# A change to a kernel

A Trainium2 kernel in Tile. Each change is traced through the code before it is run; then its result is given, and at the end why.

## The inputs

From the reference program:

~~~python
kernel_name = 'mk_recurrent_d1_jaxref_r2_9a3359'
_drawn_inputs = setup_inputs
def setup_inputs(seed: int=0):
    np.random.seed(seed)
    _w = jnp.asarray
    def _L0_attn_setup():
        import jax, jax.numpy as jnp
        import numpy as np
        D_MODEL = 512
        N_HEADS = 16
        D_K = D_MODEL // N_HEADS
        WINDOW = 256
        NEG_INF = -1e+30
        key = jax.random.key(seed)
        ks = jax.random.split(key, 9)
        d = D_MODEL
        scale = 0.02
        return {'x': jax.random.normal(ks[0], (1, 1024, d), dtype=jnp.float32), 'Wq': jax.random.normal(ks[1], (d, d), dtype=jnp.float32) * scale, 'bq': jax.random.normal(ks[2], (d,), dtype=jnp.float32) * scale, 'Wk': jax.random.normal(ks[3], (d, d), dtype=jnp.float32) * scale, 'bk': jax.random.normal(ks[4], (d,), dtype=jnp.float32) * scale, 'Wv': jax.random.normal(ks[5], (d, d), dtype=jnp.float32) * scale, 'bv': jax.random.normal(ks[6], (d,), dtype=jnp.float32) * scale, 'Wo': jax.random.normal(ks[7], (d, d), dtype=jnp.float32) * scale, 'bo': jax.random.normal(ks[8], (d,), dtype=jnp.float32) * scale}
    _L0_attn_in = _L0_attn_setup()
    def _L0_ffn_setup():
        import jax, jax.numpy as jnp
        import numpy as np
        MAX_VAL = 100.0
        key = jax.random.key(seed)
        k1, k2, k3 = jax.random.split(key, 3)
        B, S, D_IN, D_OUT = (4, 4096, 512, 512)
        x = jax.random.normal(k1, (B, S, D_IN), dtype=jnp.float32)
        weights = jax.random.normal(k2, (D_OUT, D_IN), dtype=jnp.float32)
        scale = jnp.ones((D_OUT,), dtype=jnp.float32)
        bias = jax.random.normal(k3, (D_OUT,), dtype=jnp.float32)
        return {'x': x, 'weights': weights, 'scale': scale, 'bias': bias}
    _L0_ffn_in = _L0_ffn_setup()
    _d = {'L0_attn_x': _L0_attn_in['x'], 'L0_attn_Wq': _L0_attn_in['Wq'], 'L0_attn_bq': _L0_attn_in['bq'], 'L0_attn_Wk': _L0_attn_in['Wk'], 'L0_attn_bk': _L0_attn_in['bk'], 'L0_attn_Wv': _L0_attn_in['Wv'], 'L0_attn_bv': _L0_attn_in['bv'], 'L0_attn_Wo': _L0_attn_in['Wo'], 'L0_attn_bo': _L0_attn_in['bo'], 'L0_ffn_weights': _L0_ffn_in['weights'], 'L0_ffn_scale': _L0_ffn_in['scale'], 'L0_ffn_bias': _L0_ffn_in['bias']}
    _x0 = _d['L0_attn_x']
    _d['L0_attn_x'] = jax.random.normal(jax.random.fold_in(jax.random.key(seed), 1), (8, 1024, 512), dtype=_x0.dtype)
    del _x0
    return _d
def setup_inputs(seed=0):
    import zlib
    import numpy as np
    out = dict(_drawn_inputs(seed))
    spreads = {'L0_ffn_scale': (1.0, 0.2)}
    factors = {'L0_attn_bq': 22.212, 'L0_attn_bk': 64.0, 'L0_ffn_bias': 3.253}
    for name, (base, spread) in spreads.items():
        noise = np.random.default_rng([zlib.crc32(name.encode()), seed]).standard_normal(out[name].shape)
        drawn = base * np.exp(spread * noise) if base else spread * noise
        out[name] = jnp.asarray(drawn.astype(out[name].dtype))
    for name, factor in factors.items():
        out[name] = (out[name] * factor).astype(out[name].dtype)
    return out
~~~

## The kernel

This version passes the check below.

~~~python
import math
from contextlib import ExitStack
import concourse.bass as bass
import concourse.tile as tile
from concourse import mybir
from concourse.masks import make_identity
from concourse._compat import with_exitstack
F32 = mybir.dt.float32
BF16 = mybir.dt.bfloat16
AF = mybir.ActivationFunctionType
ALU = mybir.AluOpType
AX = mybir.AxisListType
P = 128
B = 8
L = 1024
D = 512
H = 16
DK = D // H
WINDOW = 256
NT = L // P
NC = D // P
NH = P // DK
HALF = 512
EPS = 1e-5
MAX_VAL = 100.0
MASKED = -1e30
LOWEST = -3.0e38
SCALE = 1.0 / math.sqrt(DK)
NW = L // WINDOW
MT = P // NW
assert MT == 32 and DK == 32 and NW == 4
S_QUADS = [
    [(4, 0, 512)],
    [(5, 0, 512)],
    [(6, 0, 512)],
    [(7, 0, 512)],
    [(7, 512, 1024)],
    [(4, 512, 640), (6, 512, 896)],
    [(5, 512, 768), (1, 0, 256)],
    [(3, 0, 512)],
    [(0, 0, 128), (2, 0, 384)],
]
T_QUADS = [
    [(1, 0, 0)],
    [(1, 1, 0)],
    [(1, 2, 0)],
    [(1, 3, 0)],
    [(1, 4, 0)],
    [(1, 5, 128), (1, 7, 384)],
    [(1, 6, 256), (0, 2, 256)],
    [(0, 0, 0)],
    [(0, 1, 128), (0, 3, 384)],
]
NQ = len(T_QUADS)
assert NQ == len(S_QUADS)
FIRST = {1: 0, 0: 6}
LAST = {1: 6, 0: 8}
TOTAL = {1: 0, 0: 7}
@with_exitstack
def tile_gated_window_attention(
    ctx: ExitStack,
    tc: tile.TileContext,
    x: bass.AP,
    wq: bass.AP,
    bq: bass.AP,
    wk: bass.AP,
    bk: bass.AP,
    wv: bass.AP,
    bv: bass.AP,
    wo: bass.AP,
    bo: bass.AP,
    fw: bass.AP,
    fscale: bass.AP,
    fbias: bass.AP,
    out: bass.AP,
):
    nc = tc.nc
    PSUM = bass.MemoryType.PSUM
    def pool(name, bufs, **kw):
        return ctx.enter_context(tc.tile_pool(name=name, bufs=bufs, **kw))
    const = pool("const", 1)
    xpool = pool("xpool", 4)
    xres = pool("xres", 2)
    seq = pool("seq", 2)
    vpool = pool("vpool", 16)
    qk = pool("qk", 3)
    heads = pool("heads", 4)
    probs = pool("probs", 2)
    total = pool("total", 1)
    tmp = pool("tmp", 7)
    parts = pool("parts", 1)
    rows_p = pool("rows", 2)
    small = pool("small", 4)
    spill = pool("spill", 2, space=bass.MemoryType.DRAM)
    ps_q = pool("ps_q", 1, space=PSUM)
    ps_a = pool("ps_a", 2, space=PSUM)
    ps_t = pool("ps_t", 2, space=PSUM)
    def head_rows(h):
        return slice(h * DK, (h + 1) * DK)
    def bank(name, dtype=F32, n=512):
        return ps_t.tile([P, n], dtype, tag="bank", name=name)
    def temp(name):
        return tmp.tile([P, D], F32, tag="tmp", name=name)
    def tokens(a, b, it):
        return a[b].rearrange("(w m) d -> m w d", w=NW)[it * MT : (it + 1) * MT]
    xt = {}
    def load_x(b, it):
        where, tag = (vpool, "v") if (b, it // 4) == (0, 1) else (xpool, "x")
        t = where.tile([P, D], F32, tag=tag, name=f"x_{b}_{it}")
        nc.sync.dma_start(t, tokens(x, b, it))
        xt[b, it] = t
    staged = {}
    def fetch_weight(name, src, tiles, queue):
        staged[name] = [t[:, o, :] for t in tiles for o in range(t.shape[1])]
        n = D // len(tiles)
        for i, t in enumerate(tiles):
            queue.dma_start(t, src[i * n : (i + 1) * n, :].rearrange("(o p) d -> p o d", p=P))
    def chunks(where, tag, name):
        t = where.tile([P, NC, D], F32, tag=tag, name=name)
        return [t[:, 0:2, :], t[:, 2:4, :]]
    for it in range(4):
        load_x(0, it)
    fetch_weight("wk", wk, chunks(probs, "p", "wk_st"), nc.scalar)
    bq_c = const.tile([P, NC], F32, name="bq_c")
    bk_c = const.tile([P, NC], F32, name="bk_c")
    bv_c = const.tile([P, NC], F32, name="bv_c")
    with nc.allow_non_contiguous_dma(reason="three 2 KiB bias vectors, once"):
        for t, src in ((bq_c, bq), (bk_c, bk), (bv_c, bv)):
            nc.scalar.dma_start(t, src.rearrange("(c p) -> p c", p=P))
    for it in range(4, NT):
        load_x(0, it)
    fetch_weight("wq", wq, chunks(probs, "p", "wq_st"), nc.sync)
    fetch_weight("wv", wv, chunks(total, "total1", "wv_st"), nc.sync)
    fetch_weight("fw", fw, chunks(total, "total0", "fw_st"), nc.sync)
    rows = {}
    for name, src in (("fscale", fscale), ("fbias", fbias), ("bo", bo)):
        t = const.tile([P, D], F32, name=f"{name}_r")
        nc.sync.dma_start(t, src.partition_broadcast(P))
        rows[name] = t
    fetch_weight(
        "wo", wo,
        [heads.tile([P, 1, D], F32, tag="a0", name=f"wo_st_{o}") for o in range(NC)], nc.sync,
    )
    ident = const.tile([P, P], F32, name="ident")
    make_identity(nc, ident)
    identb = const.tile([P, P], BF16, name="identb")
    nc.vector.tensor_copy(identb, ident)
    neg_half = const.tile([P, 4], F32, name="neg_half")
    nc.gpsimd.memset(neg_half, -0.5)
    ones = const.tile([P, DK], F32, name="ones")
    nc.gpsimd.memset(ones, 1.0)
    neg1 = const.tile([P, P], BF16, name="neg1")
    nc.gpsimd.memset(neg1, -1.0)
    after = const.tile([P, P], BF16, name="after")
    place_of = const.tile([P, P], BF16, name="place_of")
    stage = const.tile([P, P], F32, name="stage")
    nc.gpsimd.memset(after, 0.0)
    nc.gpsimd.memset(stage, 0.0)
    for h in range(NH):
        nc.vector.tensor_copy(
            stage[h * MT : (h + 1) * MT, :].rearrange("r (m w) -> r m w", w=NW),
            ident[h * MT : (h + 1) * MT, h * MT : (h + 1) * MT].unsqueeze(2).to_broadcast([MT, MT, NW]),
        )
        own = after[h * MT : (h + 1) * MT, :].rearrange("r (m w) -> r m w", w=NW)
        nc.gpsimd.affine_select(
            out=own, in_=own, compare_op=ALU.is_ge, fill=MASKED, base=0,
            pattern=[[-1, MT], [0, NW]], channel_multiplier=1,
        )
    nc.vector.tensor_copy(place_of, stage)
    wT = {}
    copies = [0]
    def evacuate(dst, src):
        copies[0] += 1
        if copies[0] % 2:
            nc.vector.tensor_copy(dst, src)
        else:
            nc.scalar.copy(dst, src)
    def turn_weight(name):
        def turn(c):
            if c == 0:
                wT[name] = const.tile(
                    [P, NC, D], BF16 if name == "fw" else F32, name=f"{name}T"
                )
            dst = wT[name]
            ps = bank(f"{name}T_{c}")
            for o in range(NC):
                nc.tensor.transpose(
                    ps[:, o * P : (o + 1) * P], staged[name][o][:, c * P : (c + 1) * P], ident
                )
            if name == "fw":
                sg = temp(f"sign_{c}")
                nc.vector.tensor_scalar(sg, ps, 0.0, 2.0, ALU.is_ge, ALU.mult)
                nc.vector.tensor_scalar(dst[:, c, :], sg, -1.0, None, ALU.add)
            elif name == "wo":
                nc.vector.tensor_scalar(dst[:, c, :], ps, 0.5, None, ALU.mult)
            else:
                evacuate(dst[:, c, :], ps)
        return [lambda c=c: turn(c) for c in range(NC)]
    xnT = {}
    def norm_work(b, half):
        its = range(4 * half, 4 * half + 4)
        mv, rstd, shift_by, xn = {}, {}, {}, {}
        def stats(i, it):
            if i == 0:
                mv[0] = small.tile([P, 4, 2], F32, tag="mv", name=f"mv_{b}_{half}")
            st = small.tile([P, 6], F32, tag="st", name=f"st_{b}_{it}")
            nc.vector.bn_stats(st, xt[b, it])
            nc.vector.bn_aggr(mv[0][:, i, :], st)
        def scale():
            rstd[0] = small.tile([P, 4], F32, tag="rstd", name=f"rstd_{b}_{half}")
            nc.vector.tensor_scalar(rstd[0], mv[0][:, :, 1], EPS, None, ALU.add)
            nc.gpsimd.tensor_tensor(rstd[0], rstd[0], neg_half, ALU.pow)
            if b == 0:
                return
            shift_by[0] = small.tile([P, 4], F32, tag="nmr", name=f"nmr_{b}_{half}")
            nc.gpsimd.tensor_tensor(shift_by[0], mv[0][:, :, 0], rstd[0], ALU.mult)
            nc.gpsimd.tensor_scalar(shift_by[0], shift_by[0], -1.0, None, ALU.mult)
        def normalise(i, it):
            xn[it] = temp(f"xn_{b}_{it}")
            if b == 0:
                nc.vector.tensor_scalar(
                    xn[it], xt.pop((b, it)), mv[0][:, i, 0:1], rstd[0][:, i : i + 1],
                    ALU.subtract, ALU.mult,
                )
                return
            nc.scalar.activation(
                xn[it], xt.pop((b, it)), AF.Identity,
                bias=shift_by[0][:, i : i + 1], scale=rstd[0][:, i : i + 1],
            )
        def turn(i, it):
            if (b, half) not in xnT:
                xnT[b, half] = seq.tile([P, NC, HALF], F32, tag="xnT", name=f"xnT_{b}_{half}")
            ps = bank(f"xnT_ps_{b}_{it}")
            x = xn.pop(it)
            for c in range(NC):
                nc.tensor.transpose(ps[:, c * P : (c + 1) * P], x[:, c * P : (c + 1) * P], ident)
            nc.scalar.copy(
                xnT[b, half][:, :, i * P : (i + 1) * P], ps.rearrange("p (c t) -> p c t", c=NC)
            )
        return (
            [lambda i=i, it=it: stats(i, it) for i, it in enumerate(its)],
            scale,
            [lambda i=i, it=it: normalise(i, it) for i, it in enumerate(its)],
            [lambda i=i, it=it: turn(i, it) for i, it in enumerate(its)],
        )
    def xn_cols(b, it):
        return xnT[b, it // 4][:, :, (it % 4) * P : (it % 4 + 1) * P]
    vt, qt, kt, gd = {}, {}, {}, {}
    def product(name, pairs, cost, after):
        hold = []
        def chunk(i, n, pair):
            if i == 0:
                hold.append(bank(name))
            lhsT, rhs = pair()
            for q in range(NH):
                cols = head_rows(q)
                nc.tensor.matmul(
                    hold[0][cols, :], lhsT=lhsT[:, cols], rhs=rhs,
                    start=(i == 0), stop=(i == n - 1), skip_group_check=True,
                )
            if i == n - 1:
                after(hold[0])
        n = len(pairs)
        return [(cost, lambda i=i, pair=pair: chunk(i, n, pair)) for i, pair in enumerate(pairs)]
    def values_work(b, it):
        def after(ps):
            vt[b, it] = vpool.tile([P, D], F32, tag="v", name=f"v_{b}_{it}")
            nc.scalar.copy(vt[b, it], ps)
        return product(
            f"v_ps_{b}_{it}",
            [(lambda c=c: (xn_cols(b, it)[:, c, :], wT["wv"][:, c, :])) for c in range(NC)],
            0.86,
            after,
        )
    def heads_work(b, g, half, which):
        w, bias, into = {"q": ("wq", bq_c, qt), "k": ("wk", bk_c, kt)}[which]
        def after(ps):
            if (b, g) not in into:
                into[b, g] = qk.tile([P, L], F32, tag=which, name=f"{which}_{b}_{g}")
            nc.scalar.activation(
                into[b, g][:, half * HALF : (half + 1) * HALF], ps, AF.Identity,
                bias=bias[:, g : g + 1], scale=1.0,
            )
        return product(
            f"{which}_ps_{b}_{g}_{half}",
            [
                (lambda c=c: (wT[w][:, c, g * P : (g + 1) * P], xnT[b, half][:, c, :]))
                for c in range(NC)
            ],
            0.86,
            after,
        )
    def gate_work(b, it):
        part, y, t = {}, {}, {}
        def split(k):
            if k == 0:
                for i in range(3):
                    part[i] = parts.tile([P, NC, P], BF16, tag=f"x{i}", name=f"x{i}_{b}_{it}", bufs=2)
                part["rest"] = temp(f"rest_{b}_{it}").rearrange("p (c t) -> p c t", c=NC)
            src = xn_cols(b, it) if k == 0 else part["rest"]
            nc.scalar.copy(part[k], src)
            nc.gpsimd.tensor_tensor(
                part["rest"] if k == 0 else part[2], src, part[k], ALU.subtract
            )
        def after(ps):
            y[0] = temp(f"y_{b}_{it}")
            nc.vector.tensor_tensor(y[0], ps, rows["fscale"], ALU.mult)
            nc.gpsimd.tensor_tensor(y[0], y[0], rows["fbias"], ALU.add)
            nc.gpsimd.tensor_scalar(y[0], y[0], MAX_VAL, -MAX_VAL, ALU.min, ALU.max)
        def squash():
            t[0] = temp(f"t_{b}_{it}")
            nc.scalar.activation(t[0], y[0], AF.Tanh, scale=0.5)
        def finish():
            nc.vector.scalar_tensor_tensor(t[0], t[0], 1.0, y[0], ALU.add, ALU.mult)
            if b not in gd:
                gd[b] = spill.tile([NT, P, D], F32, tag="g", name=f"g_{b}")
            nc.sync.dma_start(gd[b][it], t[0])
        main = product(
            f"y_ps_{b}_{it}",
            [(lambda i=i, c=c: (part[i][:, c, :], wT["fw"][:, c, :])) for i in range(3) for c in range(NC)],
            0.22,
            after,
        )
        return lambda: split(0), lambda: split(1), main, squash, finish
    mt = const.tile([P, NT, P], BF16, name="mt")
    nc.gpsimd.memset(mt, 0.0)
    pm = const.tile([P, 2, NT, NH], F32, name="pm")
    nc.gpsimd.memset(pm, LOWEST)
    shift = {}
    def quad(name):
        return ps_q.tile([P, NH, 512], F32, tag="quad", name=name)
    def maxima_quad(b, g, n):
        sc = quad(f"s_{b}_{g}_{n}")
        at = 0
        for i, lo, hi in S_QUADS[n]:
            own = lo <= i * P < hi
            w = hi - lo
            for h in range(NH):
                nc.tensor.matmul(
                    sc[:, h, at : at + w],
                    lhsT=qt[b, g][head_rows(h), i * P : (i + 1) * P],
                    rhs=kt[b, g][head_rows(h), lo:hi],
                    start=(at == 0),
                    stop=not own,
                    skip_group_check=True,
                )
            if own:
                for h in range(NH):
                    nc.tensor.matmul(
                        sc[:, h, at + w - P : at + w],
                        lhsT=place_of[head_rows(h), :],
                        rhs=after[head_rows(h), :],
                        start=False,
                        stop=True,
                        skip_group_check=True,
                    )
            at += w
        at = 0
        for i, lo, hi in S_QUADS[n]:
            w = hi - lo
            nc.vector.tensor_reduce(
                pm[:, 0 if lo == 0 else 1, i, :], sc[:, :, at : at + w], AX.X, ALU.max
            )
            at += w
    def shift_parts(half):
        its = slice(half * 4, half * 4 + 4)
        m = small.tile([P, 4, NH], F32, tag="m", name="m")
        nc.vector.tensor_tensor(m, pm[:, 0, its, :], pm[:, 1, its, :], ALU.max)
        piece = mt.rearrange("p i (h r) -> p i h r", h=NH)[:, its]
        nc.vector.tensor_copy(piece[:, :, :, 0], m)
        nc.vector.tensor_tensor(m, m, piece[:, :, :, 0], ALU.subtract)
        nc.vector.tensor_copy(piece[:, :, :, 1], m)
        nc.vector.tensor_tensor(piece[:, :, :, 2], m, piece[:, :, :, 1], ALU.subtract)
    def shift_rows(b, g, half):
        ps = bank(f"mT_ps_{b}_{g}_{half}", BF16)
        for i in range(4):
            nc.tensor.transpose(ps[:, i * P : (i + 1) * P], mt[:, half * 4 + i, :], identb)
        t = rows_p.tile([P, HALF], BF16, tag=f"shift{half}", name=f"shift_{b}_{g}_{half}")
        nc.scalar.copy(t, ps)
        shift[b, g, half] = t
    def segments(n):
        at, segs = 0, []
        for f, j, lo in T_QUADS[n]:
            segs.append((f, j, lo, HALF - lo, at))
            at += HALF - lo
        return segs, at
    pts = {}
    def probs_quad(b, g, n):
        segs, width = segments(n)
        sc = quad(f"t_{b}_{g}_{n}")
        for k, (f, j, lo, w, at) in enumerate(segs):
            q0 = f * HALF + lo
            for h in range(NH):
                nc.tensor.matmul(
                    sc[:, h, at : at + w],
                    lhsT=kt[b, g][head_rows(h), j * P : (j + 1) * P],
                    rhs=qt[b, g][head_rows(h), q0 : q0 + w],
                    start=(k == 0),
                    stop=False,
                    skip_group_check=True,
                )
        for f, j, lo, w, at in segs:
            if j * P >= f * HALF:
                for h in range(NH):
                    nc.tensor.matmul(
                        sc[:, h, at : at + P],
                        lhsT=after[head_rows(h), :],
                        rhs=place_of[head_rows(h), :],
                        start=False,
                        stop=False,
                        skip_group_check=True,
                    )
        for f, j, lo, w, at in segs:
            for h in range(NH):
                r = slice(h * DK, h * DK + 3)
                nc.tensor.matmul(
                    sc[:, h, at : at + w],
                    lhsT=neg1[r, :],
                    rhs=shift[b, g, f][r, lo : lo + w],
                    start=False,
                    stop=True,
                    skip_group_check=True,
                )
        into = [f for f in (0, 1) if TOTAL[f] == n]
        if into:
            pt = total.tile([P, NH, HALF], F32, tag=f"total{into[0]}", name=f"p_{b}_{g}_{n}")
        else:
            pt = probs.tile([P, NH, HALF], F32, tag="p", name=f"p_{b}_{g}_{n}")
        nc.scalar.activation(pt[:, :, :width], sc[:, :, :width], AF.Exp, scale=SCALE)
        pts[b, g, n] = pt
    av = {}
    aT = {}
    def attend_quad(b, g, n):
        segs, _ = segments(n)
        for k, (f, j, lo, w, at) in enumerate(segs):
            first = n == FIRST[f]
            if first:
                av[b, g, f] = ps_a.tile([P, HALF], F32, tag="av", name=f"av_{b}_{g}_{f}")
            for h in range(NH):
                nc.tensor.matmul(
                    av[b, g, f][head_rows(h), lo : lo + w],
                    lhsT=vt[b, j][:, g * P + h * DK : g * P + (h + 1) * DK],
                    rhs=pts[b, g, n][:, h, at : at + w],
                    start=first,
                    stop=(n == LAST[f] and all(s[0] != f for s in segs[k + 1 :])),
                    skip_group_check=True,
                )
    def add_probs(b, g, n):
        def add(f, m, lo, w, at):
            t, p = pts[b, g, TOTAL[f]], pts[b, g, m]
            n_at_once = max(HALF // w, 1)
            for h in range(0, NH, n_at_once):
                hs = slice(h, h + n_at_once)
                nc.gpsimd.tensor_tensor(
                    t[:, hs, lo : lo + w], t[:, hs, lo : lo + w], p[:, hs, at : at + w], ALU.add
                )
        for f, j, lo, w, at in segments(n)[0]:
            if n > TOTAL[f]:
                add(f, n, lo, w, at)
        for f in (0, 1):
            if n == TOTAL[f]:
                for early in range(FIRST[f], n):
                    for f2, j, lo, w, at in segments(early)[0]:
                        if f2 == f:
                            add(f, early, lo, w, at)
    inv = {}
    def sum_keys(b, g, f):
        ps = bank(f"sum_{b}_{g}_{f}")
        for h in range(NH):
            nc.tensor.matmul(
                ps[head_rows(h), :],
                lhsT=ones,
                rhs=pts[b, g, TOTAL[f]][:, h, :],
                start=True,
                stop=True,
                skip_group_check=True,
            )
        inv[b, g, f] = temp(f"r_{b}_{g}_{f}")
        nc.scalar.copy(inv[b, g, f], ps)
    def invert(b, g, f, part):
        r = inv[b, g, f][:, part * P : (part + 1) * P]
        nc.vector.reciprocal(r, r)
    def normalise_heads(b, g, f, part=None):
        if part is None or part == 0:
            where, tag = (heads, f"a{f}") if b + 1 < B else (vpool, "v")
            aT[b, g, f] = where.tile([P, HALF], F32, tag=tag, name=f"aT_{b}_{g}_{f}")
        cols = slice(0, HALF) if part is None else slice(part * P, (part + 1) * P)
        nc.vector.tensor_tensor(
            aT[b, g, f][:, cols], av[b, g, f][:, cols], inv[b, g, f][:, cols], ALU.mult
        )
    back = {}
    def output_work(b, it):
        def fetch():
            g = xres.tile([P, D], F32, tag="gb", name=f"gb_{b}_{it}")
            nc.sync.dma_start(g, gd[b][it])
            xr = xres.tile([P, D], F32, tag="xb", name=f"xb_{b}_{it}")
            nc.sync.dma_start(xr, tokens(x, b, it))
            back[it] = g, xr
        def after(ps):
            gb, xr = back.pop(it)
            s = temp(f"s_{b}_{it}")
            nc.vector.tensor_tensor(s, ps, rows["bo"], ALU.add)
            nc.gpsimd.tensor_tensor(s, s, gb, ALU.mult)
            nc.gpsimd.tensor_tensor(s, s, xr, ALU.add)
            nc.sync.dma_start(tokens(out, b, it), s)
        main = product(
            f"o_ps_{b}_{it}",
            [
                (lambda g=g: (aT[b, g, it // 4][:, (it % 4) * P : (it % 4 + 1) * P], wT["wo"][:, g, :]))
                for g in range(NC)
            ],
            0.86,
            after,
        )
        return fetch, main
    def row_work():
        wide = []
        def spread():
            wide.append(temp("bvb").rearrange("p (c t) -> p c t", c=NC))
            nc.vector.tensor_copy(wide[0], bv_c.unsqueeze(2).to_broadcast([P, NC, P]))
        def after(ps):
            nc.vector.scalar_tensor_tensor(rows["bo"], rows["bo"], 0.5, ps, ALU.mult, ALU.add)
        return [(0, spread)] + product(
            "bo_ps", [(lambda c=c: (wide[0][:, c, :], wT["wo"][:, c, :])) for c in range(NC)], 0.86, after
        )
    class Block:
        def __init__(self, at, main):
            self.at, self.main, self.head, self.tail = at, main, [], []
        def work(self):
            return [(0, fn) for fn in self.head] + self.main + self.tail
    blocks = []
    def plan(b, g):
        at, more = (b, g), b + 1 < B
        def near(i, by):
            return blocks[min(max(i + by, 0), len(blocks) - 1)]
        def qk(bb, gg, half, *between):
            for i, which in enumerate("qk"):
                blocks.append(Block(at, heads_work(bb, gg, half, which)))
                if between:
                    between[i]()
        def v(it):
            blocks.append(Block(at, values_work(b + 1, it)))
        def o(it):
            fetch, main = output_work(b - 1, it)
            blocks.append(Block(at, main))
            blocks[-2].head.append(fetch)
        def gate(bb, it):
            pre0, pre1, main, squash, finish = gate_work(bb, it)
            blocks.append(Block(at, main))
            i = len(blocks) - 1
            if i < 4:
                near(i, -4).head.append(pre0)
            else:
                near(i, -4).tail.append((0, pre0))
            near(i, -1).head.append(pre1)
            later.append((i + 2, squash))
            later.append((i + 4, finish))
        def norm(half, i):
            stats, scale, normalise, turn = norm_work(b + 1, half)
            for k in range(4):
                near(i, -5 + k // 2).head.append(stats[k])
            near(i, -3).head.append(scale)
            for k in range(4):
                near(i, k // 2).head.append(normalise[k])
            for k in range(3):
                block = near(i, k + 1)
                block.main.insert(len(block.main) // 2, (0.5, turn[k]))
            near(i, 3).tail.append((0.5, turn[3]))
        n0 = len(blocks)
        if not more:
            if g < 2:
                qk(b, g + 2, 0)
                qk(b, g + 2, 1)
                for it in ((4, 5, 6, 7), (0, 1, 2, 3))[g]:
                    o(it)
            else:
                for k in range(12):
                    if k % 3 == 2:
                        gate(b, (g - 2) * 4 + k // 3)
                    else:
                        blocks.append(Block(at, [(0.3, lambda: None)]))
        elif g == 0:
            for half in range(2):
                if b == 0:
                    qk(b, 2, half, lambda: gate(0, 2 * half), lambda: gate(0, 2 * half + 1))
                    for fn in turn_weight("wo")[2 * half : 2 * half + 2]:
                        blocks.append(Block(at, [(0.5, fn)]))
                else:
                    qk(b, 2, half)
                    for it in range(4):
                        o((1 - half) * 4 + it)
            if b == 0:
                blocks.append(Block(at, row_work()))
            for it in range(4):
                blocks[n0 + 1 + it].head.append(lambda it=it: load_x(b + 1, it))
        elif g == 1:
            qk(b, 3, 0)
            gate(b, 4)
            qk(b, 3, 1, lambda: gate(b, 5), lambda: gate(b, 6))
            norm(0, n0 + 2)
            v(0)
            gate(b, 7)
            v(1)
            for it in range(4, NT):
                blocks[n0 + 3].tail.append((0, lambda it=it: load_x(b + 1, it)))
        elif g == 2:
            v(2)
            qk(b + 1, 0, 0)
            v(3)
            qk(b + 1, 0, 1)
            v(4)
            v(5)
            norm(1, n0)
        else:
            for half in range(2):
                if b + 2 < B:
                    qk(b + 1, 1, half, lambda: None, lambda: gate(b + 1, 2 * half))
                    v(6 + half)
                    gate(b + 1, 2 * half + 1)
                else:
                    qk(b + 1, 1, half)
                    v(6 + half)
    later = []
    for b in range(B):
        for g in range(NC):
            plan(b, g)
    for i, fn in later:
        if i < len(blocks):
            blocks[i].head.append(fn)
        else:
            blocks[-1].tail.append((0, fn))
    def beside(b, g):
        return [atom for block in blocks if block.at == (b, g) for atom in block.work()]
    class Beside:
        def __init__(self, work):
            self.work = list(work)
            self.cost = sum(c for c, _ in self.work)
            self.spent = 0.0
        def fill(self, share):
            while self.work and self.spent + self.work[0][0] / 2 <= share * self.cost + 1e-9:
                c, fn = self.work.pop(0)
                self.spent += c
                fn()
        def finish(self):
            self.fill(2.0)
    ctx.enter_context(tc.manual_schedule())
    norms = [norm_work(0, half) for half in range(2)]
    for stats, scale, normalise, turn in norms:
        for fn in stats + [scale]:
            fn()
        if stats is norms[0][0]:
            for k in range(4):
                normalise[k]()
                turn[k]()
            for fn in turn_weight("wk"):
                fn()
    for _, fn in heads_work(0, 0, 0, "k"):
        fn()
    for k in range(4):
        norms[1][2][k]()
        norms[1][3][k]()
    for fn in turn_weight("wq"):
        fn()
    for _, fn in heads_work(0, 0, 1, "q"):
        fn()
    start = heads_work(0, 0, 1, "k") + heads_work(0, 0, 0, "q")
    start += [(0.5, fn) for fn in turn_weight("wv")]
    for it in range(NT):
        start += values_work(0, it)
        if it == 3:
            start += [(0.5, fn) for fn in turn_weight("fw")]
    for half in range(2):
        start += heads_work(0, 1, half, "q") + heads_work(0, 1, half, "k")
    start = Beside(start)
    for n in range(NQ):
        maxima_quad(0, 0, n)
        if n == 6:
            shift_parts(1)
        if n == NQ - 1:
            shift_parts(0)
        start.fill((n + 1) / NQ)
        if n == 7:
            shift_rows(0, 0, 1)
    start.finish()
    steps = [(b, g, n) for b in range(B) for g in range(NC) for n in range(NQ)]
    side = None
    for s, (b, g, n) in enumerate(steps):
        nxt = (b, g + 1) if g + 1 < NC else (b + 1, 0)
        if nxt[0] == B:
            nxt = None
        old = None if (b, g) == (0, 0) else (b, g - 1) if g else (b - 1, NC - 1)
        if n == 0:
            side = Beside(beside(b, g))
        probs_quad(b, g, n)
        if s:
            attend_quad(*steps[s - 1])
            add_probs(*steps[s - 1])
        if n in (0, 2) and old is not None:
            end = (*old, 1 if n == 0 else 0)
            invert(*end, 2)
            invert(*end, 3)
            normalise_heads(*end)
        side.fill((n + 0.27) / NQ)
        if n == 0:
            shift_rows(b, g, 0)
        if n == 7 and nxt is not None:
            shift_rows(*nxt, 1)
        if n == LAST[1] + 2:
            sum_keys(b, g, 1)
        if n == 1 and old is not None:
            sum_keys(*old, 0)
        if nxt is not None:
            maxima_quad(*nxt, n)
            if n == 6:
                shift_parts(1)
            if n == 8:
                shift_parts(0)
        if n == LAST[1] + 2:
            invert(b, g, 1, 0)
            invert(b, g, 1, 1)
        if n == 1 and old is not None:
            invert(*old, 0, 0)
            invert(*old, 0, 1)
        if n == NQ - 1:
            side.finish()
        else:
            side.fill((n + 1) / NQ)
    b, g = B - 1, NC - 1
    attend_quad(b, g, NQ - 1)
    add_probs(b, g, NQ - 1)
    for part in (2, 3):
        invert(b, g, 1, part)
    normalise_heads(b, g, 1)
    units = {it: output_work(b, it) for it in range(NT)}
    order = (4, 5, 6, 7, 0, 1, 2, 3)
    units[4][0]()
    for i, it in enumerate(order):
        if it == 6:
            sum_keys(b, g, 0)
        if i + 1 < NT:
            units[order[i + 1]][0]()
        if it < 4:
            invert(b, g, 0, it)
            normalise_heads(b, g, 0, it)
        for _, fn in units[it][1]:
            fn()
_INS = [
    "L0_attn_x",
    "L0_attn_Wq",
    "L0_attn_bq",
    "L0_attn_Wk",
    "L0_attn_bk",
    "L0_attn_Wv",
    "L0_attn_bv",
    "L0_attn_Wo",
    "L0_attn_bo",
    "L0_ffn_weights",
    "L0_ffn_scale",
    "L0_ffn_bias",
]
_OUTS = [((B, L, D), "float32")]
def kernel(**inputs):
    import numpy as _np
    import concourse.bacc as _bacc
    import concourse.tile as _tile
    from concourse import mybir as _mybir
    from concourse.bass_utils import run_bass_kernel_spmd as _run
    nc = _bacc.Bacc("TRN2", target_bir_lowering=False, num_devices=1)
    arrays, args = {}, []
    for name in _INS:
        a = _np.ascontiguousarray(inputs[name])
        arrays[f"in_{name}_dram"] = a
        args.append(
            nc.dram_tensor(
                f"in_{name}_dram", a.shape, _mybir.dt.from_np(a.dtype), kind="ExternalInput"
            ).ap()
        )
    for i, (shape, dtype) in enumerate(_OUTS):
        dt = _mybir.dt.from_np(_np.dtype(dtype))
        args.append(nc.dram_tensor(f"out_{i}_dram", shape, dt, kind="ExternalOutput").ap())
    with _tile.TileContext(nc) as tc:
        tile_gated_window_attention(tc, *args)
    r = _run(nc, [arrays], core_ids=[0])
    got = tuple(r.results[0][f"out_{i}_dram"] for i in range(len(_OUTS)))
    return got[0]
~~~

## The check

Each version is built for the chip and then run in the instruction-level simulator with its race detector on. The run must end, and the outputs must be finite and agree with the reference within bounds. A version can fail by a data race, a semaphore race, a deadlock, NaN or inf, wrong values, a read of memory that it has not written, or a refusal by the build. The simulator fills memory that was never written with NaN and refuses most reads of bytes that still belong to an earlier tile. Tile gives a tile its slot at its first write; tiles of one tag take their slots in the order in which the code first writes them, while other ready work may be reordered; a deadlock over slots is found when the kernel is built.

## Change 1, to the kernel above

~~~diff
--- before.py
+++ after.py
@@ -82,9 +82,9 @@
     xpool = pool("xpool", 4)
     xres = pool("xres", 2)
     seq = pool("seq", 2)
-    vpool = pool("vpool", 16)
+    vpool = pool("vpool", 12)
     qk = pool("qk", 3)
-    heads = pool("heads", 4)
+    heads = pool("heads", 6)
     probs = pool("probs", 2)
     total = pool("total", 1)
     tmp = pool("tmp", 7)
@@ -167,6 +167,9 @@
             pattern=[[-1, MT], [0, NW]], channel_multiplier=1,
         )
     nc.vector.tensor_copy(place_of, stage)
+    class Work:
+        def __init__(self, cost, run, halves=None, edge=False):
+            self.cost, self.run, self.halves, self.edge = cost, run, halves, edge
     wT = {}
     copies = [0]
     def evacuate(dst, src):
@@ -248,20 +251,24 @@
     vt, qt, kt, gd = {}, {}, {}, {}
     def product(name, pairs, cost, after):
         hold = []
-        def chunk(i, n, pair):
-            if i == 0:
+        n = len(pairs)
+        def chunk(i, part=None):
+            if i == 0 and part != 1:
                 hold.append(bank(name))
-            lhsT, rhs = pair()
+            lhsT, rhs = pairs[i]()
+            at = slice(0, 512) if part is None else slice(part * 256, part * 256 + 256)
             for q in range(NH):
                 cols = head_rows(q)
                 nc.tensor.matmul(
-                    hold[0][cols, :], lhsT=lhsT[:, cols], rhs=rhs,
-                    start=(i == 0), stop=(i == n - 1), skip_group_check=True,
-                )
-            if i == n - 1:
+                    hold[0][cols, at], lhsT=lhsT[:, cols], rhs=rhs[:, at],
+                    start=(i == 0 and part != 1), stop=(i == n - 1), skip_group_check=True,
+                )
+            if i == n - 1 and part != 0:
                 after(hold[0])
-        n = len(pairs)
-        return [(cost, lambda i=i, pair=pair: chunk(i, n, pair)) for i, pair in enumerate(pairs)]
+        def work(i):
+            halves = [Work(cost / 2, lambda p=p: chunk(i, p)) for p in range(2)]
+            return Work(cost, lambda: chunk(i), halves if cost > 0.5 else None)
+        return [work(i) for i in range(n)]
     def values_work(b, it):
         def after(ps):
             vt[b, it] = vpool.tile([P, D], F32, tag="v", name=f"v_{b}_{it}")
@@ -290,7 +297,12 @@
             0.86,
             after,
         )
-    def gate_work(b, it):
+    signs = []
+    def wide_signs():
+        for c in range(NC):
+            signs.append(xpool.tile([P, D], F32, tag="x", name=f"signs_{c}"))
+            nc.gpsimd.tensor_copy(signs[c], wT["fw"][:, c, :])
+    def gate_work(b, it, plain=False):
         part, y, t = {}, {}, {}
         def split(k):
             if k == 0:
@@ -321,6 +333,14 @@
             0.22,
             after,
         )
+        if plain:
+            main = product(
+                f"y_ps_{b}_{it}",
+                [(lambda c=c: (xn_cols(b, it)[:, c, :], signs[c])) for c in range(NC)],
+                0.86,
+                after,
+            )
+            return None, None, main, squash, finish
         return lambda: split(0), lambda: split(1), main, squash, finish
     mt = const.tile([P, NT, P], BF16, name="mt")
     nc.gpsimd.memset(mt, 0.0)
@@ -482,8 +502,7 @@
         nc.vector.reciprocal(r, r)
     def normalise_heads(b, g, f, part=None):
         if part is None or part == 0:
-            where, tag = (heads, f"a{f}") if b + 1 < B else (vpool, "v")
-            aT[b, g, f] = where.tile([P, HALF], F32, tag=tag, name=f"aT_{b}_{g}_{f}")
+            aT[b, g, f] = heads.tile([P, HALF], F32, tag=f"a{f}", name=f"aT_{b}_{g}_{f}")
         cols = slice(0, HALF) if part is None else slice(part * P, (part + 1) * P)
         nc.vector.tensor_tensor(
             aT[b, g, f][:, cols], av[b, g, f][:, cols], inv[b, g, f][:, cols], ALU.mult
@@ -520,129 +539,118 @@
             nc.vector.tensor_copy(wide[0], bv_c.unsqueeze(2).to_broadcast([P, NC, P]))
         def after(ps):
             nc.vector.scalar_tensor_tensor(rows["bo"], rows["bo"], 0.5, ps, ALU.mult, ALU.add)
-        return [(0, spread)] + product(
+        return [Work(0, spread)] + product(
             "bo_ps", [(lambda c=c: (wide[0][:, c, :], wT["wo"][:, c, :])) for c in range(NC)], 0.86, after
         )
+    STEADY = (
+        "V4 G2 V5 q20 V7 G3 V6 k20 q21 G4 k21",
+        "q30 G5 k30 N0 O4 G6 q31 O5 G7 k31 O6",
+        "N1 k00' O7 V0' O0 O1 q01' O2 k01' O3",
+        "q00' V1' q11' G0' V2' k10' G1' V3' k11' q10'",
+    )
+    OPENING = (
+        "V4 G0 V5 q20 V7 G1 V6 k20 q21 k21",
+        "q30 G2 k30 G3 N0 W0 W1 q31 G4 W2 k31 W3 G5",
+        "k00' N1 G6 G7 R V0' V1' q01' k01' q00'",
+        "q11' G0' V2' k10' G1' V3' k11' q10'",
+    )
+    CLOSING = (
+        "V4 V5 q20 V7 V6 k20 q21 k21",
+        "q30 O4 k30 O5 q31 O6 k31 O7",
+        "O0 H2 O1 H3 O2 H4 O3 H5",
+        "H6 H7",
+    )
     class Block:
         def __init__(self, at, main):
             self.at, self.main, self.head, self.tail = at, main, [], []
         def work(self):
-            return [(0, fn) for fn in self.head] + self.main + self.tail
-    blocks = []
-    def plan(b, g):
-        at, more = (b, g), b + 1 < B
-        def near(i, by):
-            return blocks[min(max(i + by, 0), len(blocks) - 1)]
-        def qk(bb, gg, half, *between):
-            for i, which in enumerate("qk"):
-                blocks.append(Block(at, heads_work(bb, gg, half, which)))
-                if between:
-                    between[i]()
-        def v(it):
-            blocks.append(Block(at, values_work(b + 1, it)))
-        def o(it):
-            fetch, main = output_work(b - 1, it)
-            blocks.append(Block(at, main))
-            blocks[-2].head.append(fetch)
-        def gate(bb, it):
-            pre0, pre1, main, squash, finish = gate_work(bb, it)
-            blocks.append(Block(at, main))
-            i = len(blocks) - 1
-            if i < 4:
-                near(i, -4).head.append(pre0)
+            return [Work(0, fn) for fn in self.head] + self.main + [Work(0, fn) for fn in self.tail]
+    blocks, links = [], []
+    def link(i, fn, tail=False):
+        links.append((i, fn, tail))
+    def plan(b, g, text):
+        for word in text.split():
+            kind, number = word[0], word.strip("'")[1:]
+            bb = b + word.count("'")
+            i = len(blocks)
+            if kind == "N":
+                half = int(number)
+                stats, scale, normalise, turn = norm_work(b + 1, half)
+                for k in range(4):
+                    link(i - 3 + k // 2, stats[k])
+                    link(i + 1 + k // 2, normalise[k])
+                    link(i + 2 + k // 2, Work(0.5, turn[k], edge=True))
+                link(i - 1, scale)
+                continue
+            if kind in "qk":
+                main = heads_work(bb, int(number[0]), int(number[1]), kind)
+            elif kind == "V":
+                main = values_work(bb, int(number))
+            elif kind == "W":
+                main = [Work(0.5, turn_weight("wo")[int(number)])]
+            elif kind == "R":
+                main = row_work()
+            elif kind == "O":
+                fetch, main = output_work(b - 1, int(number))
+                link(i - 1, fetch)
             else:
-                near(i, -4).tail.append((0, pre0))
-            near(i, -1).head.append(pre1)
-            later.append((i + 2, squash))
-            later.append((i + 4, finish))
-        def norm(half, i):
-            stats, scale, normalise, turn = norm_work(b + 1, half)
-            for k in range(4):
-                near(i, -5 + k // 2).head.append(stats[k])
-            near(i, -3).head.append(scale)
-            for k in range(4):
-                near(i, k // 2).head.append(normalise[k])
-            for k in range(3):
-                block = near(i, k + 1)
-                block.main.insert(len(block.main) // 2, (0.5, turn[k]))
-            near(i, 3).tail.append((0.5, turn[3]))
-        n0 = len(blocks)
-        if not more:
-            if g < 2:
-                qk(b, g + 2, 0)
-                qk(b, g + 2, 1)
-                for it in ((4, 5, 6, 7), (0, 1, 2, 3))[g]:
-                    o(it)
-            else:
-                for k in range(12):
-                    if k % 3 == 2:
-                        gate(b, (g - 2) * 4 + k // 3)
-                    else:
-                        blocks.append(Block(at, [(0.3, lambda: None)]))
-        elif g == 0:
-            for half in range(2):
-                if b == 0:
-                    qk(b, 2, half, lambda: gate(0, 2 * half), lambda: gate(0, 2 * half + 1))
-                    for fn in turn_weight("wo")[2 * half : 2 * half + 2]:
-                        blocks.append(Block(at, [(0.5, fn)]))
-                else:
-                    qk(b, 2, half)
-                    for it in range(4):
-                        o((1 - half) * 4 + it)
-            if b == 0:
-                blocks.append(Block(at, row_work()))
-            for it in range(4):
-                blocks[n0 + 1 + it].head.append(lambda it=it: load_x(b + 1, it))
-        elif g == 1:
-            qk(b, 3, 0)
-            gate(b, 4)
-            qk(b, 3, 1, lambda: gate(b, 5), lambda: gate(b, 6))
-            norm(0, n0 + 2)
-            v(0)
-            gate(b, 7)
-            v(1)
-            for it in range(4, NT):
-                blocks[n0 + 3].tail.append((0, lambda it=it: load_x(b + 1, it)))
-        elif g == 2:
-            v(2)
-            qk(b + 1, 0, 0)
-            v(3)
-            qk(b + 1, 0, 1)
-            v(4)
-            v(5)
-            norm(1, n0)
-        else:
-            for half in range(2):
-                if b + 2 < B:
-                    qk(b + 1, 1, half, lambda: None, lambda: gate(b + 1, 2 * half))
-                    v(6 + half)
-                    gate(b + 1, 2 * half + 1)
-                else:
-                    qk(b + 1, 1, half)
-                    v(6 + half)
-    later = []
+                pre0, pre1, main, squash, finish = gate_work(bb, int(number), kind == "H")
+                if pre0 is not None:
+                    link(i - 4, pre0, i >= 4)
+                    link(i - 1, pre1)
+                link(i + 2, squash)
+                link(i + 4, finish)
+            blocks.append(Block((b, g), main))
     for b in range(B):
         for g in range(NC):
-            plan(b, g)
-    for i, fn in later:
-        if i < len(blocks):
-            blocks[i].head.append(fn)
+            n0 = len(blocks)
+            plan(b, g, (OPENING if b == 0 else STEADY if b + 1 < B else CLOSING)[g])
+            if b + 1 == B:
+                if g == 0:
+                    link(n0 + 2, wide_signs)
+            elif g == 0:
+                for it in range(4):
+                    link(n0 + 1 + it, lambda b=b, it=it: load_x(b + 1, it))
+            elif g == 1:
+                for it in range(4, NT):
+                    link(n0 + (6 if b == 0 else 5), lambda b=b, it=it: load_x(b + 1, it), True)
+    for i, fn, tail in links:
+        block = blocks[min(max(i, 0), len(blocks) - 1)]
+        if isinstance(fn, Work):
+            block.main.insert(len(block.main) // 2, fn)
+        elif tail or i >= len(blocks):
+            block.tail.append(fn)
         else:
-            blocks[-1].tail.append((0, fn))
+            block.head.append(fn)
     def beside(b, g):
-        return [atom for block in blocks if block.at == (b, g) for atom in block.work()]
+        return [work for block in blocks if block.at == (b, g) for work in block.work()]
     class Beside:
-        def __init__(self, work):
+        def __init__(self, work, own):
             self.work = list(work)
-            self.cost = sum(c for c, _ in self.work)
-            self.spent = 0.0
-        def fill(self, share):
-            while self.work and self.spent + self.work[0][0] / 2 <= share * self.cost + 1e-9:
-                c, fn = self.work.pop(0)
-                self.spent += c
-                fn()
+            self.own = list(own)
+        def share(self):
+            even = (sum(w.cost for w in self.work) + sum(self.own)) / len(self.own)
+            return even - self.own.pop(0)
+        def fill(self, want):
+            spent, edge = 0.0, []
+            while self.work:
+                w = self.work[0]
+                if w.edge:
+                    edge.append(w)
+                elif spent + w.cost / 2 <= want + 1e-9:
+                    w.run()
+                elif w.halves and spent + w.cost / 4 <= want:
+                    self.work[0:1] = w.halves
+                    continue
+                else:
+                    break
+                spent += w.cost
+                self.work.pop(0)
+            for w in edge:
+                w.run()
+            return spent
         def finish(self):
-            self.fill(2.0)
+            self.fill(1e9)
     ctx.enter_context(tc.manual_schedule())
     norms = [norm_work(0, half) for half in range(2)]
     for stats, scale, normalise, turn in norms:
@@ -654,43 +662,46 @@
                 turn[k]()
             for fn in turn_weight("wk"):
                 fn()
-    for _, fn in heads_work(0, 0, 0, "k"):
-        fn()
+    for w in heads_work(0, 0, 0, "k"):
+        w.run()
     for k in range(4):
         norms[1][2][k]()
         norms[1][3][k]()
     for fn in turn_weight("wq"):
         fn()
-    for _, fn in heads_work(0, 0, 1, "q"):
-        fn()
+    for w in heads_work(0, 0, 1, "q"):
+        w.run()
     start = heads_work(0, 0, 1, "k") + heads_work(0, 0, 0, "q")
-    start += [(0.5, fn) for fn in turn_weight("wv")]
-    for it in range(NT):
+    start += heads_work(0, 1, 1, "q") + heads_work(0, 1, 0, "k")
+    start += [Work(0.5, fn) for fn in turn_weight("wv")]
+    start += heads_work(0, 1, 1, "k") + heads_work(0, 1, 0, "q")
+    for it in range(4):
         start += values_work(0, it)
-        if it == 3:
-            start += [(0.5, fn) for fn in turn_weight("fw")]
-    for half in range(2):
-        start += heads_work(0, 1, half, "q") + heads_work(0, 1, half, "k")
-    start = Beside(start)
+    start += [Work(0.5, fn) for fn in turn_weight("fw")]
+    start = Beside(start, [0] * NQ)
     for n in range(NQ):
         maxima_quad(0, 0, n)
         if n == 6:
             shift_parts(1)
         if n == NQ - 1:
             shift_parts(0)
-        start.fill((n + 1) / NQ)
+        start.fill(start.share())
         if n == 7:
             shift_rows(0, 0, 1)
     start.finish()
     steps = [(b, g, n) for b in range(B) for g in range(NC) for n in range(NQ)]
     side = None
     for s, (b, g, n) in enumerate(steps):
-        nxt = (b, g + 1) if g + 1 < NC else (b + 1, 0)
-        if nxt[0] == B:
-            nxt = None
+        last = (b, g) == (B - 1, NC - 1)
+        nxt = None if last else (b, g + 1) if g + 1 < NC else (b + 1, 0)
         old = None if (b, g) == (0, 0) else (b, g - 1) if g else (b - 1, NC - 1)
+        turn = {0: (b, g, 0), 7: (*nxt, 1) if nxt else None}.get(n)
+        add = {LAST[1] + 2: (b, g, 1), 1: (*old, 0) if old else None}.get(n)
         if n == 0:
-            side = Beside(beside(b, g))
+            own = [0.6, 0.86 * (old is not None), 0, 0, 0, 0, 0, 0.6 * (not last), 0.86]
+            side = Beside(beside(b, g), own)
+        mine = side.own[0]
+        share = side.share()
         probs_quad(b, g, n)
         if s:
             attend_quad(*steps[s - 1])
@@ -700,37 +711,29 @@
             invert(*end, 2)
             invert(*end, 3)
             normalise_heads(*end)
-        side.fill((n + 0.27) / NQ)
-        if n == 0:
-            shift_rows(b, g, 0)
-        if n == 7 and nxt is not None:
-            shift_rows(*nxt, 1)
-        if n == LAST[1] + 2:
-            sum_keys(b, g, 1)
-        if n == 1 and old is not None:
-            sum_keys(*old, 0)
+        share -= side.fill(min(max(1.15 - mine, 0.0), share) if nxt else share)
+        if turn:
+            shift_rows(*turn)
+        if add:
+            sum_keys(*add)
         if nxt is not None:
             maxima_quad(*nxt, n)
             if n == 6:
                 shift_parts(1)
             if n == 8:
                 shift_parts(0)
-        if n == LAST[1] + 2:
-            invert(b, g, 1, 0)
-            invert(b, g, 1, 1)
-        if n == 1 and old is not None:
-            invert(*old, 0, 0)
-            invert(*old, 0, 1)
+        if add:
+            for part in range(4 if last and n == 8 else 2):
+                invert(*add, part)
+            if last and n == 8:
+                normalise_heads(*add)
         if n == NQ - 1:
             side.finish()
         else:
-            side.fill((n + 1) / NQ)
+            side.fill(share)
     b, g = B - 1, NC - 1
     attend_quad(b, g, NQ - 1)
     add_probs(b, g, NQ - 1)
-    for part in (2, 3):
-        invert(b, g, 1, part)
-    normalise_heads(b, g, 1)
     units = {it: output_work(b, it) for it in range(NT)}
     order = (4, 5, 6, 7, 0, 1, 2, 3)
     units[4][0]()
@@ -742,8 +745,8 @@
         if it < 4:
             invert(b, g, 0, it)
             normalise_heads(b, g, 0, it)
-        for _, fn in units[it][1]:
-            fn()
+        for w in units[it][1]:
+            w.run()
 _INS = [
     "L0_attn_x",
     "L0_attn_Wq",
~~~

### Trace

1. Hunks in order.
 - Pools: `vpool` goes 16→12 and `heads` 4→6, tags `v`, `a0`, `a1`.
 - `Work` adds cost, halves and edge.
 - `product` can split a chunk into 256-column halves of one PSUM bank.
 - `wide_signs` puts four F32 tiles in `xpool` tag `x`; `gate_work(plain)` uses them.
 - `normalise_heads` always uses `heads`.
 - Planning becomes the texts `OPENING`, `STEADY`, `CLOSING` with `link(i, fn, tail)`.
 - `Beside` budgets per step with `share()` and two `fill` calls.
 - The start does only V0–V3, and the step loop takes in the last `invert` of parts 2 and 3 and the last normalise for f=1, at n=8.

2. SBUF. `vpool` loses 4 × 2 KiB per partition. `heads` gains 2 slots on each of two tags, also 4 × 2 KiB, so the total is unchanged.

3. Split chunks. Could the second half clear the first half's written bits? `start=(i == 0 and part != 1)` sets the flag on part 0 only. Part 1 of chunk 0 then finds its columns' bits clear and overwrites, as the Trainium skill's PSUM page describes. `after` runs only with `part != 0`. The values hold.

4. Twelve `v` slots. At batch b, g=2 and 3, eight tiles of b plus V0'–V3' make 12. V4' is first written in the next g=0, after `attend_quad(*steps[s - 1])` for (b,3,8) has been emitted. At b=0, four x tiles plus V0–V3 make 8, and V4–V7 make 12. No shortage.

5. Is V6 made before its reader? `attend_quad` of n=6 is emitted at step 7. In `STEADY[0]`, V6 ends at cost 22.48, while the budget through step 6 is about 28. It is in time, and V4, V5 and V7 also precede their quads.

6. `xnT` has 2 slots. N0's turns sit in the middle of q31 and the block after it, past q30, k30 and G0–G3. N1's turns follow G7's splits. An edge work is delayed to the end of its fill, but the first consumer of the new half, q01', lies 5.16 of cost later, more than one fill holds. Closed.

7. `parts` has `bufs=2` for each of x0, x1, x2. Gate i writes x0 at the tail of block i−4 (`link(i - 4, pre0, i >= 4)`). That tile needs the slot of the gate two before it. Is that gate's main always earlier than block i−4?
 - `STEADY` spaces gates by three or more blocks, so it is.
 - `OPENING` indices: g0 is blocks 0–9. g1 is q30 10, G2 11, k30 12, G3 13, W0 14, W1 15, q31 16, G4 17, W2 18, k31 19, W3 20, G5 21. g2 is k00' 22, G6 23, G7 24.
 - G5's x0 is written at the tail of 17, G6's at the tail of 19, G7's at the tail of 20. G5's main is block 21.
 So G7's `nc.scalar.copy(part[0], src)` is emitted while G5 and G6 hold both x0 slots. It must wait for G5's first four chunks (i=0, c=0..3).

8. Is that wait harmless? ScalarE's work is in written order under `tc.manual_schedule()`, so later ScalarE work waits behind the copy. The `Exp` of a step emitted after it would be stuck. `quad` has one slot, so `maxima_quad` on TensorE cannot start before that `Exp`. The question is whether a step boundary falls between the copy and G5's fourth chunk, with a `maxima_quad` between.

9. Run (b,g)=(0,1). Work costs 13.76 (q, k) + 10.56 (gates) + 2.0 (W) + 2.0 (turns) = 28.32. `own` is [.6,.86,0,0,0,0,0,.6,.86]. Step by step:
 - n=0: share 2.871. First fill (0.55) spends .86, second spends 2.15. Left 25.31.
 - n=1: share 2.594. .43, then ten G2 chunks, 2.20. Left 22.68.
 - n=2: share 3.449. 1.30 + 2.15. Left 19.23.
 - n=3: share 3.448. 1.09 + 2.48. Left 15.66.
 - n=4: share 3.424. 1.36 + 1.86, two turns included. Left 12.44.
 - n=5: share 3.475. 1.29 + 2.75. Left 8.40.
 - n=6: share 3.287. 1.10 + 2.44. Left 4.86, which is two k31 chunks, W3 and G5 (1.72 + .5 + 2.64), so the sum agrees.
 - n=7: share (4.86+1.46)/2 − .6 = 2.56. First fill spends .86. The second has 1.70: k31's last chunk to .86, W3 to 1.36, then the zero-cost tail of W3, which holds G7's split 0. G5 chunk 0 (1.47 ≤ 1.70) and chunk 1 (1.69 ≤ 1.70) follow; chunk 2 fails at 1.91.

10. Step n=8. `probs_quad(0,1,8)` puts its matmuls on TensorE and its `Exp` on ScalarE, behind G7's copy. The first fill gets 1.15 − .86 = .29. Chunk 2 runs (.11), chunk 3 needs .33 and stops. Then `sum_keys` and `maxima_quad(0,2,8)` are emitted, and only afterwards chunk 3 in `side.finish()`.
 The cycle: G7's copy waits for G5 chunk 3 to release x0. Chunk 3 stands behind `maxima_quad(0,2,8)` on TensorE, whose `quad` slot waits for the `Exp` of (0,1,8). That `Exp` stands behind G7's copy on ScalarE.

11. Could something break the cycle? The third x0 tile cannot take a slot early, because G6's main (block 23) is later still. The copy and `Exp` share an engine in written order under `tc.manual_schedule()`; how that call treats order is not printed beyond its name. Whether ready work could pass a blocked slot request there rests on the builder.

12. Other places, briefly. In the last batch `wide_signs` takes four x slots after the last loads were popped in normalise. `H` uses F32 operands of matching type on both sides. Last-step `invert` of all four parts precedes `normalise_heads`, and its final attend for f=1 (n=6) is already emitted.

13. Weighing: steps 2–6 close. The slot cycle of steps 7–10 is met in the first batch and, with engine queues in written order, on every run. It follows from the printed costs, with a margin of .01 at chunk 1; without chunk 1 fewer chunks would run, and the cycle would remain. Forecast: a deadlock over the x0 slots, found at build. The remaining doubt is reordering by the scheduler.

Verdict before the run: it deadlocks (chance of passing: 14 in 100).

### Result

The version deadlocked.

~~~text
DeadlockException: Deadlock detected!
Tile x0_0_7_2121 (needed by I-2125, InstTensorCopy from kernel.py::313) is waiting for a slot of tag 'x0' of pool 'parts' (bufs=2); all of that tag's slots are held by x0_0_5_2025, x0_0_6_2100.
Tile s_0_2_8_2188 (needed by I-2189, InstMatmult from kernel.py::359) is waiting for a slot of tag 'quad' of pool 'ps_q' (bufs=1); all of that tag's slots are held by t_0_1_8_2144.
If the tiles on a line above must be live at the same time, raise bufs= for their tag or give some of them another tag.
  line 784, in kernel: with _tile.TileContext(nc) as tc:
~~~

## Trying a fix

Steps 7 to 10 found it: G7's copy into x0_0_7 precedes G5's main while x0_0_5 and x0_0_6 hold both slots; s_0_2_8 and t_0_1_8 close the ring. The same slip on tag tmp: R's spread wants an eighth tile beside four xn, two y and G6's t.

~~~diff
--- before.py
+++ after.py
@@ -551,6 +551,6 @@
     OPENING = (
         "V4 G0 V5 q20 V7 G1 V6 k20 q21 k21",
-        "q30 G2 k30 G3 N0 W0 W1 q31 G4 W2 k31 W3 G5",
-        "k00' N1 G6 G7 R V0' V1' q01' k01' q00'",
+        "q30 G2 k30 G3 N0 W0 W1 q31 G4 W2 k31 G5 W3",
+        "k00' N1 G6 G7 V0' V1' R q01' k01' q00'",
         "q11' G0' V2' k10' G1' V3' k11' q10'",
     )
~~~

G5 becomes block 20, so G7's split at that block's tail follows G5's main. R at block 27 follows two finished temporaries and keeps q01' at block 28, clear of the delayed turns. SBUF is unchanged. N0's second pair of normalised tiles still fills all seven tmp slots at block 16, outside the life of an inverse. A miscounted slot elsewhere is the main risk. Chance of passing: 82 in 100.

The patched version passed the check.

The run confirms that the two changed lines together remove the deadlock; the patched version was not run on a chip. The patch cures the fault: G7's copy into x0 now follows G5's main in written order. G5's own split is written one block earlier, W3 after G5, and R after V1'; no part of the change is lost. No run tested the move of R alone, so the shortage on tag tmp is a count from the code, not proven.

## Why change 1 failed

A tile's first write that precedes, in written order, the reads that free its slot can close a ring through the engine queues. The rule comes from the code and the message.

In the earlier passing kernel G5 was block 17 and G7 block 21. G7's copy then sat at the tail of block 17, after G5's main.

On a chip. The build stops while the instructions are being ordered, so no program exists and nothing reaches a chip.

The trace in hindsight. The forecast was right. Step 7 decided it, by numbering the `OPENING` blocks, and steps 8 to 10 built the ring that the message names. The recount of steps 9 and 10 agrees.

Step 11 left open what `tc.manual_schedule()` does with order, since its body is not printed; the result settles that no reordering broke the ring here. The slot and space closures of steps 2 to 6 and 12 were not contradicted by the patched version. None of them counted the tiles of tag `tmp`.

To carry over. When a change reorders work units whose first writes are issued a fixed number of places ahead, number the new order and check that each early write comes after the last read by the unit whose slot it reuses. Where it does not, follow that wait through the engine queues and the other slot waits, and see whether it leads back to the read that would free the slot.
